# Label-conditioned low-rank projection followed by a masked state-space convolution residual

A Trainium2 kernel in raw Bass, and a series of changes to it. Each change is traced through the code, then its result is given.

For each of 32 heads the first pass multiplies the input by a shared matrix plus a label-selected low-rank term, using high and low float32r parts that ScalarE and VectorE split for TensorE. GpSimd builds the arguments of a diagonal state-space kernel, ScalarE and VectorE supply its functions, and TensorE forms the kernel in `k_ps`, a view of `turn_ps`, between two runs of heads. ScalarE copies it to `k_sb`, SP stores it to `k_pad` in DRAM and loads it back as shifted windows. The second pass convolves each head with its windows, and VectorE writes the result over `x_slot` where the position lies inside the sequence length. Every engine runs its own stream, and counting semaphores such as `x_used`, `lowst_hi2`, `k_product` and `k_out` order the buffers.

## The inputs

The reference program's inputs, by name, type and shape:

~~~text
x: float32 [128, 32, 512]
itok_B_0_2: int32 [128]
itok_B_78_3631: int32 [128]
L0_cond_W: float32 [512, 512]
L0_cond_lora_A: float32 [5, 512, 32]
L0_cond_lora_B_w: float32 [512, 32]
L1_cond_log_dt: float32 [32]
L1_cond_C: float32 [32, 64, 2]
L1_cond_log_A_real: float32 [32, 64]
L1_cond_A_imag: float32 [32, 64]
L1_cond_D: float32 [32]
~~~

## The kernel

This version passes the check below.

~~~python
from contextlib import ExitStack
import math
import concourse.bass as bass
from concourse import mybir
F32 = mybir.dt.float32
F32R = mybir.dt.float32r
BF16 = mybir.dt.bfloat16
I32 = mybir.dt.int32
ALU = mybir.AluOpType
ACT = mybir.ActivationFunctionType
AX = mybir.AxisListType
P = 128
H = 32
L = 512
CH = L // P
NLAB = 5
RANK = 32
LOW = NLAB * RANK
LORA_SCALING = 0.5
NST = 64
LB = 32
LA = L // LB
HG = P // LA
NG = H // HG
PADK = P + L
TR = 6
FIRST, TURNS = 4, 4
LAST = FIRST + TURNS * TR
HALF = L // 2
WA = L + LOW
WARM = 10
XG = 4
PIECES = [(0, slice(HALF, WA)), (0, slice(0, HALF)), (1, slice(HALF, WA)), (1, slice(0, HALF)),
          (2, slice(0, WA)), (3, slice(0, WA))]
UNROLL = 4
ACT_KGEN_HEAD = 12
DVE_KGEN_HEAD = 16
PE_KGEN_HEAD = 20
T_HEAD = H - 4
ROUND = 1.5 * 2.0 ** 23
LN2_HI = 0.693145751953125
LN2_LO = 1.42860682030941723e-6
def conditioned_residual(nc, xt, idx, wa, lora_bt, log_dt, ssm, d_skip, out):
    ctx = ExitStack()
    with ctx:
        def sb(name, shape, dt=F32):
            return ctx.enter_context(nc.sbuf_tensor(name, shape, dt))
        def ps(name, shape):
            return ctx.enter_context(nc.psum_tensor(name, shape, F32))
        def sem(name):
            return ctx.enter_context(nc.semaphore(name))
        x_all = sb("x_all", [P, H, L])
        x_slot = sb("x_slot", [P, TR, L])
        xt_hi = sb("xt_hi", [P, 2, L], F32R)
        xt_lo = sb("xt_lo", [P, 2, L], F32R)
        w_raw = sb("w_raw", [P, CH, WA])
        w_hi = sb("w_hi", [P, CH, WA], F32R)
        w_lo = sb("w_lo", [P, CH, WA], F32R)
        b_raw = sb("b_raw", [3 * RANK, L])
        b_stack = sb("b_stack", [3 * RANK, L], F32R)
        low_stack = sb("low_stack", [3 * RANK, 2, P], F32R)
        wait_mark = sb("wait_mark", [1, TR])
        low_prod = sb("low_prod", [P, 2, LOW])
        low_sel = sb("low_sel", [P, 2, RANK])
        warm = sb("warm", [P, L], BF16)
        ident = sb("ident", [P, P])
        idx_i = sb("idx_i", [P, 2], I32)
        idx_f = sb("idx_f", [P, 2])
        lab_neg = sb("lab_neg", [P, 1])
        lab_iota = sb("lab_iota", [P, NLAB, RANK])
        lab_mask = sb("lab_mask", [P, NLAB, RANK])
        l_iota = sb("l_iota", [P, L])
        len_mask = sb("len_mask", [P, L], I32)
        logs = sb("logs", [P, 2, H])
        prm = sb("prm", [P, 3, H])
        d_row = sb("d_row", [1, H])
        ex = sb("ex", [P, 2, H])
        e_k = sb("e_k", [P, 2, H])
        e_r = sb("e_r", [P, 2, H])
        e_p = sb("e_p", [P, 2, H])
        e_i = sb("e_i", [P, 2, H], I32)
        half_a = sb("half_a", [P, H])
        re_dta = sb("re_dta", [P, H])
        turns = sb("turns", [P, H])
        tmp = sb("tmp", [P, 12, H])
        recip = sb("recip", [P, H])
        ramp_b = sb("ramp_b", [P, LB])
        ramp_a = sb("ramp_a", [P, LA])
        shift = sb("shift", [P, 2])
        sign = sb("sign", [P, 1])
        NQ, NP = H * LB, H * LA
        phase = sb("phase", [P, NQ + 2 * NP + 2 * H])
        whole = sb("whole", [P, NQ + 2 * NP + 2 * H])
        mag = sb("mag", [P, NQ + NP])
        k_d = sb("k_d", [1, H, LA])
        k_one = sb("k_one", [1, HG])
        k_sb = sb("k_sb", [P, NG, HG * LB])
        zeros = sb("zeros", [H, P])
        t_raw = sb("t_raw", [P, TR, L])
        t_hi = sb("t_hi", [P, TR, L], F32R)
        t_lo = sb("t_lo", [P, TR, L], F32R)
        k_pad = nc.dram_tensor("k_pad", (H, PADK), F32).ap()
        turn_ps = ps("turn_ps", [P, 2, L])
        y_ps = [ps(f"y_ps{i}", [P, 2, L]) for i in range(2)] + [turn_ps]
        lowt_ps = ps("lowt_ps", [P, 2, L])
        xt_ps = [turn_ps[:, i, :] for i in range(2)]
        k_ps = turn_ps[:].rearrange("p b (g n) -> p (b g) n", n=HG * LB)
        y1 = [y[:, :, 0:HALF] for y in y_ps]
        low_ps = [y[:, 1, HALF:HALF + LOW] for y in y_ps]
        y2 = [y[:, 0, :] for y in y_ps]
        x_hi = [xt_hi[:, 0, :], xt_hi[:, 1, :], t_hi[:, 0, :], t_hi[:, 1, :]]
        x_lo = [xt_lo[:, 0, :], xt_lo[:, 1, :], t_lo[:, 0, :], t_lo[:, 1, :]]
        x_load = [sem(f"x_load{i}") for i in range(3)]
        x_here = sem("x_here")
        w_load = [sem(f"w_load{c}") for c in range(CH)]
        w_load_first = sem("w_load_first")
        b_load = sem("b_load")
        idx_load = sem("idx_load")
        prm_load = sem("prm_load")
        t_load = [sem(f"t_load{i}") for i in range(TR)]
        k_stored = sem("k_stored")
        zeros_stored = sem("zeros_stored")
        out_stored = [sem(f"out_stored{i}") for i in range(TR)]
        warm_zero = sem("warm_zero")
        consts = sem("consts")
        ident_zero = sem("ident_zero")
        w_plus_dve = sem("w_plus_dve")
        w_plus = sem("w_plus")
        w_split = sem("w_split")
        b_split = sem("b_split")
        hi_done = sem("hi_done")
        dve_own = sem("dve_own")
        masks = sem("masks")
        x_used = sem("x_used")
        slot_full = sem("slot_full")
        xt_done = sem("xt_done")
        xt_hi_done = sem("xt_hi_done")
        xt_lo_done = sem("xt_lo_done")
        low_done = sem("low_done")
        low_read = sem("low_read")
        sel_done = sem("sel_done")
        lowt_done = sem("lowt_done")
        lowst_hi = sem("lowst_hi")
        lowst_hi2 = sem("lowst_hi2")
        lowst_done = sem("lowst_done")
        y_done = sem("y_done")
        y_read = sem("y_read")
        pool_own = sem("pool_own")
        k_args = sem("k_args")
        k_funcs = sem("k_funcs")
        k_den = sem("k_den")
        k_recip = sem("k_recip")
        k_factors = sem("k_factors")
        k_product = sem("k_product")
        k_out = sem("k_out")
        t_hi_done = sem("t_hi_done")
        t_lo_done = sem("t_lo_done")
        block = ctx.enter_context(nc.Block())
        def f32(ap):
            return ap.bitcast(F32)
        @block.sync
        def _(sp):
            def load_x(first, last, i):
                sp.dma_start(x_all[:, first:last, :], xt[:, first:last, :]).then_inc(x_load[i % 3], 16)
            def x_arrived(first, last, i):
                sp.wait_ge(x_load[i % 3], 16 * (i // 3 + 1))
                sp.nop().then_inc(x_here, last - first)
            def load_w(c):
                w = slice(0, HALF if c == 0 else WA)
                sp.dma_start(w_raw[:, c, w], wa[c * P:(c + 1) * P, w]).then_inc(w_load[c], 16)
            loads = [(0, 1), (1, 2), (2, XG)] + [(h, h + XG) for h in range(XG, H, XG)]
            load_x(*loads[0], 0)
            c, w = PIECES[0]
            sp.dma_start(w_raw[:, c, w], wa[0:P, w]).then_inc(w_load_first, 16)
            load_w(0)
            load_x(*loads[1], 1)
            load_w(1)
            load_w(2)
            load_w(3)
            sp.dma_start(idx_i[:], idx).then_inc(idx_load, 16)
            load_x(*loads[2], 2)
            for r in range(3):
                sp.dma_start(b_raw[r * RANK:(r + 1) * RANK, :], lora_bt).then_inc(b_load, 16)
            for half in range(2):
                rows = slice(NST * half, NST * half + NST)
                sp.dma_start(logs[rows, 1, :], ssm[:, 0, :]).then_inc(prm_load, 16)
                sp.dma_start(prm[rows, :, :], ssm[:, 1:4, :]).then_inc(prm_load, 16)
            sp.dma_start(logs[:, 0, :], log_dt.rearrange("(o h) -> o h", o=1).broadcast_to([P, H]))\
                .then_inc(prm_load, 16)
            sp.dma_start(d_row[:], d_skip.rearrange("(o h) -> o h", o=1)).then_inc(prm_load, 16)
            for i, (first, last) in enumerate(loads):
                x_arrived(first, last, i)
                if i + 3 < len(loads):
                    load_x(*loads[i + 3], i + 3)
            sp.wait_ge(consts, 4)
            sp.dma_start(k_pad[:, L:PADK], zeros[:]).then_inc(zeros_stored, 16)
            sp.wait_ge(k_out, 1)
            for j in range(HG):
                rows = k_pad[j:H:HG, 0:L].rearrange("g (a b) -> a g b", b=LB)
                sp.dma_start(rows, k_sb[LA * j:LA * j + LA, :, LB * j:LB * j + LB]).then_inc(k_stored, 16)
            sp.wait_ge(k_stored, 16 * HG)
            sp.wait_ge(zeros_stored, 16)
            def load_t(k, slot):
                window = bass.AP(k_pad.tensor, k * PADK, [[1, P], [1, L]])
                sp.dma_start(t_raw[:, slot, :], window).then_inc(t_load[slot], 16)
            def store(h, slot):
                sp.wait_ge(y_read, h + H + 1)
                sp.dma_start(out[:, bass.ds(h, 1), :], x_slot[:, slot:slot + 1, :]).then_inc(out_stored[slot], 16)
            for k in range(TR):
                load_t(k, k)
            for k in range(TR, FIRST + 4):
                sp.wait_ge(t_lo_done, k - TR + 1)
                load_t(k, k % TR)
            for h in range(FIRST):
                store(h, h)
            with sp.Fori(0, TURNS) as turn:
                for u in range(TR):
                    h = turn * TR + FIRST + u
                    sp.wait_ge(t_lo_done, h - 1)
                    load_t(h + 4, (FIRST + u + 4) % TR)
                    store(h, (FIRST + u) % TR)
            for h in range(LAST, H - 1):
                store(h, h % TR)
            u = (H - 1) % TR
            for half in range(2):
                cols = slice(half * HALF, (half + 1) * HALF)
                sp.wait_ge(y_read, 2 * H + half)
                sp.dma_start(out[:, H - 1:H, cols], x_slot[:, u:u + 1, cols]).then_inc(out_stored[u], 16)
            for slot in range(TR):
                sp.wait_ge(out_stored[slot], 16 * (len(range(slot, H, TR)) + (slot == u)))
        @block.gpsimd
        def _(pool):
            own = [0]
            def step(ins):
                own[0] += 1
                ins.then_inc(pool_own, 1)
                pool.wait_ge(pool_own, own[0])
            g = nc.gpsimd
            g.memset(ident[:], 0.0).then_inc(ident_zero, 1)
            pool.wait_ge(ident_zero, 1)
            g.affine_select(out=ident[:], in_=ident[:], compare_op=ALU.not_equal, fill=1.0, base=0,
                            pattern=[[-1, P]], channel_multiplier=1).then_inc(consts, 1)
            g.iota(lab_iota[:], pattern=[[1, NLAB], [0, RANK]], base=0, channel_multiplier=0,
                   allow_small_or_imprecise_dtypes=True).then_inc(consts, 1)
            g.iota(l_iota[:], pattern=[[1, L]], base=0, channel_multiplier=0,
                   allow_small_or_imprecise_dtypes=True).then_inc(consts, 1)
            g.memset(zeros[:], 0.0).then_inc(consts, 1)
            step(g.iota(ramp_b[:], pattern=[[-1, LB]], base=LB - 1, channel_multiplier=0,
                        allow_small_or_imprecise_dtypes=True))
            step(g.iota(ramp_a[:], pattern=[[-LB, LA]], base=LB * (LA - 1), channel_multiplier=0,
                        allow_small_or_imprecise_dtypes=True))
            step(g.memset(shift[:], 0.0))
            step(g.memset(shift[0:NST, 0:1], 0.25))
            step(g.memset(shift[NST:P, 1:2], 0.25))
            step(g.memset(sign[0:NST, :], 1.0))
            step(g.memset(sign[NST:P, :], -1.0))
            step(g.memset(k_d[:], 0.0))
            step(g.memset(k_one[:], 1.0))
            for c in range(1, CH):
                d = slice(c * P, c * P + P)
                pool.wait_ge(w_load[c], 16)
                g.tensor_tensor(w_raw[:, c, d], w_raw[:, c, d], ident[:], ALU.add).then_inc(w_plus, 1)
            pool.wait_ge(prm_load, 16 * 6)
            def ts(o, i, s1, s2, op0, op1):
                step(g.tensor_scalar(o, i, s1, s2, op0, op1))
            def tt(o, a, b, op):
                step(g.tensor_tensor(o, a, b, op))
            ts(k_d[:, :, LA - 1], d_row[:], 1.0, 1.0, ALU.add, ALU.mult)
            ts(logs[:], logs[:], -87.0, 88.0, ALU.max, ALU.min)
            ts(e_k[:], logs[:], 1.0 / math.log(2.0), ROUND, ALU.mult, ALU.add)
            ts(e_k[:], e_k[:], 1.0, -ROUND, ALU.mult, ALU.add)
            ts(e_p[:], e_k[:], -LN2_HI, 0.0, ALU.mult, ALU.add)
            tt(e_r[:], logs[:], e_p[:], ALU.add)
            ts(e_p[:], e_k[:], -LN2_LO, 0.0, ALU.mult, ALU.add)
            tt(e_r[:], e_r[:], e_p[:], ALU.add)
            ts(e_p[:], e_r[:], 1.0 / math.factorial(7), 1.0 / math.factorial(6), ALU.mult, ALU.add)
            for n in range(5, -1, -1):
                tt(e_p[:], e_p[:], e_r[:], ALU.mult)
                ts(e_p[:], e_p[:], 1.0, 1.0 / math.factorial(n), ALU.mult, ALU.add)
            ts(e_i[:], e_k[:], 127.0, float(2 ** 23), ALU.add, ALU.mult)
            tt(ex[:], e_p[:], e_i[:].bitcast(F32), ALU.mult)
            dt, neg_re = ex[:, 0, :], ex[:, 1, :]
            a_im, c_re, c_im = prm[:, 0, :], prm[:, 1, :], prm[:, 2, :]
            tt(re_dta[:], dt, neg_re, ALU.mult)
            ts(re_dta[:], re_dta[:], -1.0, 0.0, ALU.mult, ALU.add)
            ts(half_a[:], re_dta[:], 0.5, 0.0, ALU.mult, ALU.add)
            tt(turns[:], a_im, dt, ALU.mult)
            ts(turns[:], turns[:], 1.0 / (2.0 * math.pi), 0.0, ALU.mult, ALU.add)
            def outer(o, v, ramp, n):
                tt(o.rearrange("p (h n) -> p h n", n=n), v.unsqueeze(2).to_broadcast([P, H, n]),
                   ramp.unsqueeze(1).to_broadcast([P, H, n]), ALU.mult)
            q_at, u_at, v_at, s_at = 0, NQ, NQ + NP, NQ + 2 * NP
            outer(phase[:, q_at:u_at], turns[:], ramp_b[:], LB)
            outer(phase[:, u_at:v_at], turns[:], ramp_a[:], LA)
            ts(phase[:, v_at:s_at], phase[:, u_at:v_at], shift[:, 1:2], 1.0, ALU.add, ALU.mult)
            ts(phase[:, q_at:v_at], phase[:, q_at:v_at], shift[:, 0:1], 1.0, ALU.add, ALU.mult)
            ts(phase[:, s_at:s_at + H], turns[:], 0.5, 0.0, ALU.mult, ALU.add)
            ts(phase[:, s_at + H:], turns[:], 1.0, 0.0, ALU.mult, ALU.add)
            ts(whole[:], phase[:], 1.0, ROUND, ALU.mult, ALU.add)
            ts(whole[:], whole[:], 1.0, -ROUND, ALU.mult, ALU.add)
            tt(phase[:], phase[:], whole[:], ALU.subtract)
            outer(mag[:, 0:NQ], re_dta[:], ramp_b[:], LB)
            outer(mag[:, NQ:NQ + NP], re_dta[:], ramp_a[:], LA)
            g.nop().then_inc(k_args, 1)
            pool.wait_ge(k_funcs, 3)
            tanh, sin_half, sin_one = half_a[:], phase[:, s_at:s_at + H], phase[:, s_at + H:]
            q = phase[:, q_at:u_at]
            u, v = phase[:, u_at:v_at], phase[:, v_at:s_at]
            T = [tmp[:, i, :] for i in range(12)]
            tt(T[0], neg_re, neg_re, ALU.mult)
            tt(T[1], a_im, a_im, ALU.mult)
            tt(T[0], T[0], T[1], ALU.add)
            ts(T[1], tanh, -1.0, 1.0, ALU.mult, ALU.add)
            own[0] += 1
            g.tensor_tensor(T[2], T[0], T[1], ALU.mult).then_inc(pool_own, 1)
            pool.wait_ge(pool_own, own[0])
            g.nop().then_inc(k_den, 1)
            ts(T[3], tanh, 1.0, 0.0, ALU.add, ALU.add)
            tt(T[4], sin_half, sin_half, ALU.mult)
            tt(T[4], T[4], T[3], ALU.mult)
            tt(T[4], tanh, T[4], ALU.subtract)
            ts(T[4], T[4], 2.0, 0.0, ALU.mult, ALU.add)
            tt(T[5], T[3], sin_one, ALU.mult)
            tt(T[6], T[5], a_im, ALU.mult)
            tt(T[7], T[4], neg_re, ALU.mult)
            tt(T[6], T[6], T[7], ALU.subtract)
            tt(T[7], T[5], neg_re, ALU.mult)
            tt(T[8], T[4], a_im, ALU.mult)
            tt(T[7], T[7], T[8], ALU.add)
            tt(T[8], c_re, T[6], ALU.mult)
            tt(T[9], c_im, T[7], ALU.mult)
            tt(T[9], T[8], T[9], ALU.add)
            tt(T[8], c_re, T[7], ALU.mult)
            tt(T[10], c_im, T[6], ALU.mult)
            tt(T[10], T[8], T[10], ALU.subtract)
            pool.wait_ge(k_recip, 1)
            ts(recip[:], recip[:], 2.0, 0.0, ALU.mult, ALU.add)
            tt(T[9], T[9], recip[:], ALU.mult)
            ts(T[9], T[9], sign[:], 1.0, ALU.mult, ALU.mult)
            tt(T[10], T[10], recip[:], ALU.mult)
            tt(q, q, mag[:, 0:NQ], ALU.mult)
            tt(u, u, mag[:, NQ:NQ + NP], ALU.mult)
            tt(v, v, mag[:, NQ:NQ + NP], ALU.mult)
            def by_head(o, i, c):
                tt(o.rearrange("p (h n) -> p h n", n=LA), i.rearrange("p (h n) -> p h n", n=LA),
                   c.unsqueeze(2).to_broadcast([P, H, LA]), ALU.mult)
            by_head(u, u, T[9])
            by_head(v, v, T[10])
            own[0] += 1
            g.tensor_tensor(u, u, v, ALU.add).then_inc(pool_own, 1)
            pool.wait_ge(pool_own, own[0])
            g.nop().then_inc(k_factors, 1)
            def split_t(k, slot):
                pool.wait_ge(t_hi_done, k + 1)
                g.tensor_tensor(t_lo[:, slot, :], t_raw[:, slot, :], f32(t_hi[:, slot, :]),
                                ALU.subtract).then_inc(t_lo_done, 1)
            with pool.Fori(0, H // TR) as turn:
                for slot in range(TR):
                    split_t(turn * TR + slot, slot)
            for k in range(H // TR * TR, H):
                split_t(k, k % TR)
        @block.scalar
        def _(act):
            s = nc.scalar
            def fill_slot(slot, head):
                s.copy(x_slot[:, slot, :], x_all[:, head, :] if isinstance(head, int)
                       else x_all[:, bass.ds(head, 1), :]).then_inc(slot_full, 1)
            def split_x_hi(h, slot):
                if isinstance(h, int) and h < 4:
                    act.wait_ge(x_load[min(h, 2)], 16)
                else:
                    act.wait_ge(x_here, h + 1)
                    act.wait_ge(x_used, h - 1)
                s.copy(x_hi[slot],
                       x_all[:, h, :] if isinstance(h, int)
                       else x_all[:, bass.ds(h, 1), :]).then_inc(xt_hi_done, 1)
            def split_x1_hi(h, slot):
                act.wait_ge(xt_done, h + 1)
                s.copy(x_hi[slot], xt_ps[slot]).then_inc(xt_hi_done, 1)
            def split_t_hi(k, slot, turn):
                act.wait_ge(t_load[slot], 16 * (turn + 1))
                s.copy(t_hi[:, slot, :], t_raw[:, slot, :]).then_inc(t_hi_done, 1)
            split_x_hi(0, 0)
            for i, (c, w) in enumerate(PIECES):
                if i == 0:
                    act.wait_ge(w_load_first, 16)
                elif i == 1:
                    act.wait_ge(w_plus_dve, 1)
                elif i == 2:
                    act.wait_ge(w_load[c], 16)
                else:
                    act.wait_ge(w_plus, c)
                s.copy(w_hi[:, c, w], w_raw[:, c, w]).then_inc(hi_done, 1)
                if i == 1:
                    split_x_hi(1, 1)
            split_x_hi(2, 2)
            split_x_hi(3, 3)
            act.wait_ge(b_load, 48)
            s.mul(b_stack[:], b_raw[:], LORA_SCALING).then_inc(hi_done, 1)
            def turned_low(h, p):
                act.wait_ge(lowt_done, h + 1)
                s.copy(low_stack[0:RANK, p, :], lowt_ps[0:RANK, p, 0:P]).then_inc(lowst_hi, 1)
                act.wait_ge(lowst_hi, h + 1)
                s.copy(low_stack[2 * RANK:3 * RANK, p, :], f32(low_stack[0:RANK, p, :]))\
                    .then_inc(lowst_hi2, 1)
            def pass1(h, p, last=False):
                turned_low(h, p)
                if last:
                    act.wait_ge(x_used, h + 1)
                    split_x1_hi(h + 2 - H, p)
                else:
                    split_x_hi(h + 2, p)
            def heads(first, last):
                with act.Fori(0, (last - first) // UNROLL) as turn:
                    for u in range(UNROLL):
                        pass1(turn * UNROLL + first + u, (first + u) % 2)
            turned_low(0, 0)
            turned_low(1, 1)
            turned_low(2, 0)
            split_x_hi(4, 0)
            pass1(3, 1)
            heads(UNROLL, ACT_KGEN_HEAD)
            act.wait_ge(k_args, 1)
            s.activation(half_a[:], half_a[:], ACT.Tanh).then_inc(k_funcs, 1)
            s.activation(mag[:], mag[:], ACT.Exp).then_inc(k_funcs, 1)
            pass1(ACT_KGEN_HEAD, 0)
            pass1(ACT_KGEN_HEAD + 1, 1)
            s.activation(phase[:], phase[:], ACT.Sin, scale=2.0 * math.pi).then_inc(k_funcs, 1)
            pass1(ACT_KGEN_HEAD + 2, 0)
            pass1(ACT_KGEN_HEAD + 3, 1)
            heads(ACT_KGEN_HEAD + UNROLL, PE_KGEN_HEAD)
            act.wait_ge(k_product, 1)
            s.copy(k_sb[:], k_ps).then_inc(k_out, 1)
            heads(PE_KGEN_HEAD, T_HEAD)
            for h in range(T_HEAD, H):
                if h > T_HEAD:
                    k = h - T_HEAD - 1
                    act.wait_ge(y_read, k + 1)
                    fill_slot(k, k)
                pass1(h, h % 2, last=h + 2 >= H)
                split_t_hi(h - T_HEAD, h - T_HEAD, 0)
            def pass2(h, u):
                act.wait_ge(y_done, h + H)
                split_x1_hi(h + 1, (u + 1) % 2)
            act.wait_ge(y_read, 4)
            fill_slot(3, 3)
            pass2(1, 1)
            fill_slot(4, 4)
            for h in range(2, FIRST):
                pass2(h, h)
                split_t_hi(h + 2, h + 2, 0)
                if h + 3 >= TR:
                    act.wait_ge(out_stored[(h + 3) % TR], 16)
                fill_slot((h + 3) % TR, h + 3)
            with act.Fori(0, TURNS) as turn:
                for u in range(TR):
                    h = turn * TR + FIRST + u
                    pass2(h, (FIRST + u) % TR)
                    split_t_hi(h + 2, u, turn + 1)
                    slot = (u + 1) % TR
                    act.wait_ge(out_stored[slot], (turn + 1 + (u + 1) // TR) * 16)
                    fill_slot(slot, h + 3)
            for h in range(LAST, H - 1):
                pass2(h, h % TR)
                if h + 2 < H:
                    split_t_hi(h + 2, (h + 2) % TR, (h + 2) // TR)
                if h + 3 < H:
                    act.wait_ge(out_stored[(h + 3) % TR], (h + 3) // TR * 16)
                    fill_slot((h + 3) % TR, h + 3)
        @block.tensor
        def _(pe):
            mm = nc.tensor.matmul
            def transposes(h, slot, ring):
                pe.wait_ge(slot_full, h + 1)
                if not (isinstance(h, int) and h < 2):
                    pe.wait_ge(xt_lo_done, h + H - 1)
                for c in range(CH):
                    last = nc.tensor.transpose(xt_ps[slot][:, c * P:(c + 1) * P], x_slot[:, ring, c * P:(c + 1) * P],
                                               ident[:])
                last.then_inc(xt_done, 1)
            def times_b(h, p, y):
                pe.wait_ge(lowst_hi2, h + 1)
                pe.wait_ge(lowst_done, h + 1)
                for bank in range(2):
                    last = mm(y_ps[y][:, bank, 0:HALF], low_stack[:, p, :],
                              b_stack[:, bank * HALF:(bank + 1) * HALF], start=False, stop=True,
                              skip_group_check=True)
                last.then_inc(y_done, 1)
            def products(p, y, bank, c):
                n = HALF if bank == 0 else WA - HALF
                o = y_ps[y][:, bank, 0:n]
                w = slice(bank * HALF, bank * HALF + n)
                hi, lo = (t[p][:, c * P:(c + 1) * P] for t in (x_hi, x_lo))
                mm(o, hi, w_hi[:, c, w], start=(c == 0), stop=False, skip_group_check=True)
                mm(o, hi, w_lo[:, c, w], start=False, stop=False, skip_group_check=True)
                return mm(o, lo, w_hi[:, c, w], start=False, stop=False, skip_group_check=True)
            def turn_low(h, p):
                pe.wait_ge(sel_done, h + 1)
                nc.tensor.transpose(lowt_ps[0:RANK, p, 0:P], low_sel[:, p, :], ident[:]).then_inc(lowt_done, 1)
            def wait_x(h):
                pe.wait_ge(xt_hi_done, h + 1)
                pe.wait_ge(xt_lo_done, h + 1)
            def pass1(h, p, slot=None, read=None, last_y=None, to_pass2=False):
                slot = p if slot is None else slot
                wait_x(h)
                pe.wait_ge(y_read, h - 1 if read is None else read)
                for c in range(CH):
                    last = products(slot, p, 1, c)
                    if c == 1:
                        times_b(h - 1, 1 - p, 1 - p if last_y is None else last_y)
                last.then_inc(low_done, 1)
                for c in range(CH - 1):
                    products(slot, p, 0, c)
                turn_low(h, p)
                products(slot, p, 0, CH - 1).then_inc(x_used, 1)
                if to_pass2:
                    transposes(h + 2 - H, p, h + 2 - H)
            def heads(first, last):
                with pe.Fori(0, (last - first) // UNROLL) as turn:
                    for u in range(UNROLL):
                        pass1(turn * UNROLL + first + u, (first + u) % 2)
            pe.wait_ge(warm_zero, 1)
            for _ in range(WARM):
                mm(lowt_ps[:, 1, :], warm[:, 0:P], warm[:], start=True, stop=True)
            y_of = (1, 0, 2)
            piece_of = ((2, 1), (4, 3), (5, 5), (6, 6))
            for h, c in ((0, 0), (1, 0), (0, 1), (1, 1), (0, 2), (1, 2), (2, 0), (2, 1), (2, 2)):
                if c == 0:
                    wait_x(h)
                pe.wait_ge(w_split, piece_of[c][1])
                products(h, y_of[h], 1, c)
                pe.wait_ge(w_split, piece_of[c][0])
                products(h, y_of[h], 0, c)
            pe.wait_ge(w_split, len(PIECES))
            for h in range(3):
                products(h, y_of[h], 1, CH - 1).then_inc(low_done, 1)
            turn_low(0, 0)
            products(0, y_of[0], 0, CH - 1).then_inc(x_used, 1)
            turn_low(1, 1)
            products(1, y_of[1], 0, CH - 1).then_inc(x_used, 1)
            pe.wait_ge(b_split, 1)
            times_b(0, 0, y_of[0])
            products(2, y_of[2], 0, CH - 1).then_inc(x_used, 1)
            times_b(1, 1, y_of[1])
            turn_low(2, 0)
            pass1(3, 1, slot=3, read=1, last_y=y_of[2])
            heads(UNROLL, PE_KGEN_HEAD)
            pe.wait_ge(k_factors, 1)
            for g in range(NG):
                pq = phase[:, NQ + g * HG * LA:NQ + (g + 1) * HG * LA]
                mm(k_ps[:, g, :], pq, phase[:, g * HG * LB:(g + 1) * HG * LB], start=True, stop=False,
                   skip_group_check=True)
                at_zero = k_ps[:, g, :].rearrange("p (h b) -> p h b", b=LB)[:, :, LB - 1]
                last = mm(at_zero, k_d[:, g * HG:(g + 1) * HG, :].rearrange("o h a -> o (h a)"),
                          k_one[:], start=False, stop=True, skip_group_check=True)
            last.then_inc(k_product, 1)
            heads(PE_KGEN_HEAD, T_HEAD)
            for h in range(T_HEAD, H):
                if h == H - 2:
                    pe.wait_ge(k_out, 1)
                pass1(h, h % 2, to_pass2=h + 2 >= H)
            def pass2(h, u, ahead=True, last_b=False):
                p = u % 2
                if ahead:
                    transposes(h + 1, 1 - p, (u + 1) % TR)
                pe.wait_ge(xt_hi_done, h + H + 1)
                pe.wait_ge(xt_lo_done, h + H + 1)
                pe.wait_ge(t_hi_done, h + 1)
                pe.wait_ge(t_lo_done, h + 1)
                pe.wait_ge(y_read, h + H - 1)
                for c in range(CH):
                    o, t, xc = y2[p][:, 0:L - c * P], slice(c * P, L), slice(c * P, (c + 1) * P)
                    mm(o, xt_hi[:, p, xc], t_hi[:, u, t], start=(c == 0), stop=False)
                    mm(o, xt_hi[:, p, xc], t_lo[:, u, t], start=False, stop=False)
                    last = mm(o, xt_lo[:, p, xc], t_hi[:, u, t], start=False, stop=(c == CH - 1))
                    if last_b and c == 0:
                        times_b(H - 1, 1, 1)
                last.then_inc(y_done, 1)
            for h in range(FIRST):
                pass2(h, h, ahead=h > 0, last_b=h == 0)
            with pe.Fori(0, TURNS) as turn:
                for u in range(TR):
                    pass2(turn * TR + FIRST + u, (FIRST + u) % TR)
            for h in range(LAST, H - 1):
                pass2(h, h % TR)
            u, p = (H - 1) % TR, (H - 1) % 2
            pe.wait_ge(xt_hi_done, 2 * H)
            pe.wait_ge(xt_lo_done, 2 * H)
            pe.wait_ge(t_hi_done, H)
            pe.wait_ge(t_lo_done, H)
            pe.wait_ge(y_read, 2 * H - 2)
            for half in range(2):
                chunks = (half + 1) * CH // 2
                for c in range(chunks):
                    m0 = (1 - half) * HALF
                    n = min(HALF, L - c * P - m0)
                    o, t = y_ps[p][:, half, 0:n], slice(c * P + m0, c * P + m0 + n)
                    xc = slice(c * P, (c + 1) * P)
                    mm(o, xt_hi[:, p, xc], t_hi[:, u, t], start=(c == 0), stop=False)
                    mm(o, xt_hi[:, p, xc], t_lo[:, u, t], start=False, stop=False)
                    last = mm(o, xt_lo[:, p, xc], t_hi[:, u, t], start=False, stop=(c == chunks - 1))
                last.then_inc(y_done, 1)
        @block.vector
        def _(dve):
            v = nc.vector
            own = [0]
            def step(ins):
                own[0] += 1
                ins.then_inc(dve_own, 1)
                dve.wait_ge(dve_own, own[0])
            def split_x_lo(h, slot):
                dve.wait_ge(xt_hi_done, h + 1)
                v.tensor_tensor(x_lo[slot], x_all[:, h, :] if isinstance(h, int) else x_all[:, bass.ds(h, 1), :],
                                f32(x_hi[slot]), ALU.subtract).then_inc(xt_lo_done, 1)
            def split_x1_lo(h, slot):
                dve.wait_ge(xt_hi_done, h + H + 1)
                v.tensor_tensor(x_lo[slot], xt_ps[slot], f32(x_hi[slot]), ALU.subtract)\
                    .then_inc(xt_lo_done, 1)
            v.memset(warm[:], 0.0).then_inc(warm_zero, 1)
            split_x_lo(0, 0)
            dve.wait_ge(consts, 1)
            dve.wait_ge(w_load[0], 16)
            v.tensor_tensor(w_raw[:, 0, 0:P], w_raw[:, 0, 0:P], ident[:], ALU.add).then_inc(w_plus_dve, 1)
            for i, (c, w) in enumerate(PIECES):
                dve.wait_ge(hi_done, i + 1)
                v.tensor_tensor(w_lo[:, c, w], w_raw[:, c, w], f32(w_hi[:, c, w]), ALU.subtract)\
                    .then_inc(w_split, 1)
                if i == 1:
                    split_x_lo(1, 1)
            split_x_lo(2, 2)
            dve.wait_ge(idx_load, 16)
            lab_f, len_f = idx_f[:, 0:1], idx_f[:, 1:2]
            step(v.tensor_copy(idx_f[:], idx_i[:]))
            step(v.tensor_scalar(lab_neg[:], lab_f, 0.0, float(NLAB), ALU.is_lt, ALU.mult))
            step(v.tensor_tensor(lab_f, lab_f, lab_neg[:], ALU.add))
            step(v.tensor_scalar(lab_f, lab_f, 0.0, float(NLAB - 1), ALU.max, ALU.min))
            dve.wait_ge(consts, 3)
            v.tensor_scalar(lab_mask[:], lab_iota[:], lab_f, None, ALU.is_equal).then_inc(masks, 1)
            split_x_lo(3, 3)
            dve.wait_ge(hi_done, len(PIECES) + 1)
            lo = slice(2 * RANK, 3 * RANK)
            v.scalar_tensor_tensor(b_stack[lo, :], b_raw[lo, :], LORA_SCALING, f32(b_stack[lo, :]),
                                   ALU.mult, ALU.subtract).then_inc(b_split, 1)
            dve.wait_ge(masks, 1)
            def take_x1(h, y):
                dve.wait_ge(y_done, h + 1)
                v.memset(wait_mark[:, y:y + 1], 0.0)
                xh = x_all[:, bass.ds(h, 1), :].rearrange("p o (b n) -> p (o b) n", b=2)
                v.tensor_copy(xh, y1[y]).then_inc(y_read, 1)
            def select_low(h, p, y):
                dve.wait_ge(low_done, h + 1)
                v.tensor_tensor(low_prod[:, p, :], low_ps[y], lab_mask[:].rearrange("p l r -> p (l r)"),
                                ALU.mult).then_inc(low_read, 1)
                dve.wait_ge(low_read, h + 1)
                v.tensor_reduce(low_sel[:, p, :], low_prod[:, p, :].rearrange("p (l r) -> p r l", l=NLAB),
                                AX.X, ALU.add).then_inc(sel_done, 1)
            def split_low(h, p):
                dve.wait_ge(lowst_hi, h + 1)
                v.tensor_tensor(low_stack[RANK:2 * RANK, p, :], lowt_ps[0:RANK, p, 0:P],
                                f32(low_stack[0:RANK, p, :]), ALU.subtract).then_inc(lowst_done, 1)
            def pass1(h, p, last=False, last_y=None):
                take_x1(h - 1, 1 - p if last_y is None else last_y)
                select_low(h, p, p)
                split_low(h, p)
                if last:
                    split_x1_lo(h + 2 - H, p)
                else:
                    split_x_lo(h + 2, p)
            def heads(first, last):
                with dve.Fori(0, (last - first) // UNROLL) as turn:
                    for u in range(UNROLL):
                        pass1(turn * UNROLL + first + u, (first + u) % 2)
            y_of = (1, 0, 2)
            select_low(0, 0, y_of[0])
            select_low(1, 1, y_of[1])
            split_low(0, 0)
            select_low(2, 0, y_of[2])
            split_low(1, 1)
            take_x1(0, y_of[0])
            split_low(2, 0)
            take_x1(1, y_of[1])
            split_x_lo(4, 0)
            v.tensor_scalar(len_mask[:], l_iota[:], len_f, None, ALU.is_lt).then_inc(masks, 1)
            pass1(3, 1, last_y=y_of[2])
            heads(UNROLL, DVE_KGEN_HEAD)
            dve.wait_ge(k_den, 1)
            v.reciprocal(recip[:], tmp[:, 2, :]).then_inc(k_recip, 1)
            heads(DVE_KGEN_HEAD, T_HEAD)
            for h in range(T_HEAD, H):
                pass1(h, h % 2, last=h + 2 >= H)
            take_x1(H - 1, 1)
            def pass2(h, u, ahead=True):
                if ahead:
                    split_x1_lo(h + 1, (u + 1) % 2)
                dve.wait_ge(y_done, h + H + 1)
                v.memset(wait_mark[:, u:u + 1], 0.0)
                dve.wait_ge(masks, 2)
                v.copy_predicated(x_slot[:, u, :], len_mask[:], y2[u % 2][:, ::-1]).then_inc(y_read, 1)
            for h in range(FIRST):
                pass2(h, h, ahead=h > 0)
            with dve.Fori(0, TURNS) as turn:
                for u in range(TR):
                    pass2(turn * TR + FIRST + u, (FIRST + u) % TR)
            for h in range(LAST, H - 1):
                pass2(h, h % TR)
            u, p = (H - 1) % TR, (H - 1) % 2
            for half in range(2):
                cols = slice(half * HALF, (half + 1) * HALF)
                dve.wait_ge(y_done, 2 * H + half)
                v.copy_predicated(x_slot[:, u, cols], len_mask[:, cols],
                                  y_ps[p][:, half, 0:HALF][:, ::-1]).then_inc(y_read, 1)
def kernel(x, itok_B_0_2, itok_B_78_3631, L0_cond_W, L0_cond_lora_A, L0_cond_lora_B_w,
           L1_cond_log_dt, L1_cond_C, L1_cond_log_A_real, L1_cond_A_imag, L1_cond_D):
    import numpy as np
    import concourse.bacc as bacc
    from concourse.bass_utils import run_bass_kernel_spmd
    C = np.asarray(L1_cond_C)
    ssm = np.stack([np.asarray(L1_cond_log_A_real).T, np.asarray(L1_cond_A_imag).T,
                    C[:, :, 0].T, C[:, :, 1].T], axis=1)
    arrays = {
        "xt": np.asarray(x).reshape(P, H, CH, P).transpose(3, 1, 2, 0).reshape(P, H, L),
        "idx": np.stack([np.asarray(itok_B_0_2), np.asarray(itok_B_78_3631)], axis=1),
        "wa": np.concatenate([np.asarray(L0_cond_W).T,
                              np.asarray(L0_cond_lora_A).transpose(1, 0, 2).reshape(L, LOW)], axis=1),
        "lora_bt": np.asarray(L0_cond_lora_B_w).T,
        "log_dt": np.asarray(L1_cond_log_dt),
        "ssm": ssm,
        "d_skip": np.asarray(L1_cond_D),
    }
    arrays = {"in_" + k: np.ascontiguousarray(v) for k, v in arrays.items()}
    nc = bacc.Bacc("TRN2", target_bir_lowering=False, num_devices=1)
    args = [nc.dram_tensor(k, v.shape, mybir.dt.from_np(v.dtype), kind="ExternalInput").ap()
            for k, v in arrays.items()]
    out = nc.dram_tensor("out_0", (P, H, L), F32, kind="ExternalOutput").ap()
    conditioned_residual(nc, *args, out)
    r = run_bass_kernel_spmd(nc, [arrays], core_ids=[0])
    return r.results[0]["out_0"]
~~~

## The check

Each version is built for the chip and then run in the instruction-level simulator with its race detector on. The run must end, and the outputs must be finite and agree with the reference within bounds. A version can fail by a data race (a PSUM bank conflict among them), a semaphore race, a deadlock, NaN or inf, wrong values, a read of memory that it has not written, or a refusal by the build. The simulator fills memory that was never written with NaN and refuses most reads of bytes that still belong to an earlier tile.

## Change 1, to the kernel above

~~~diff
--- before.py
+++ after.py
@@ -35,7 +35,7 @@
 UNROLL = 4
 ACT_KGEN_HEAD = 12
 DVE_KGEN_HEAD = 16
-PE_KGEN_HEAD = 20
+PE_KGEN_HEAD = 24
 T_HEAD = H - 4
 ROUND = 1.5 * 2.0 ** 23
 LN2_HI = 0.693145751953125
@@ -431,7 +431,8 @@
             heads(ACT_KGEN_HEAD + UNROLL, PE_KGEN_HEAD)
             act.wait_ge(k_product, 1)
             s.copy(k_sb[:], k_ps).then_inc(k_out, 1)
-            heads(PE_KGEN_HEAD, T_HEAD)
+            for h in range(PE_KGEN_HEAD, T_HEAD):
+                pass1(h, h % 2)
             for h in range(T_HEAD, H):
                 if h > T_HEAD:
                     k = h - T_HEAD - 1
@@ -554,7 +555,8 @@
                 last = mm(at_zero, k_d[:, g * HG:(g + 1) * HG, :].rearrange("o h a -> o (h a)"),
                           k_one[:], start=False, stop=True, skip_group_check=True)
             last.then_inc(k_product, 1)
-            heads(PE_KGEN_HEAD, T_HEAD)
+            for h in range(PE_KGEN_HEAD, T_HEAD):
+                pass1(h, h % 2)
             for h in range(T_HEAD, H):
                 if h == H - 2:
                     pe.wait_ge(k_out, 1)
~~~

The change moves PE_KGEN_HEAD from 20 to 24 and replaces the Fori over the heads from there to T_HEAD with a Python loop on ScalarE and TensorE. Two things are to be checked: whether the waits around k_factors, k_product and k_out form no cycle, and whether pass1 with integer heads uses the same slots and semaphore counts as the Fori form.

TensorE runs heads 4 to 23 in five trips before `pe.wait_ge(k_factors, 1)`. GpSimd raises `k_factors` after `k_funcs` 3, which ScalarE raises behind head 13, and `k_recip` 1, which VectorE raises behind head 15. Neither needs a TensorE head past 15. ScalarE's head 23 needs `lowt_done` 24 and `x_used` 24, and TensorE's `pass1` of head 23 raises both ahead of its `k_factors` wait. ScalarE then waits for `k_product`, copies, and raises `k_out` ahead of head 24. TensorE asks for `k_out` only at head 30. The edges run from `k_factors` to `k_product` to `k_out` and never back.

Both Python loops make heads 24 to 27 with p = 0, 1, 0, 1, which `(first + u) % 2` also gives for first = 24. In `split_x_hi` the heads 26 to 29 fail `h < 4`, so they take the branch of a register head: `x_here` 27 to 30, `x_used` 25 to 28. TensorE keeps `slot` at p, waits for `y_read` 23 to 26, and `times_b` waits for `lowst_hi2` and `lowst_done` 24 to 27. Every head still increments each count once.

Verdict: it passes the check.

Result: the version passed the check.

## Change 2, to the kernel above

~~~diff
--- before.py
+++ after.py
@@ -505,33 +505,33 @@
                 wait_x(h)
                 pe.wait_ge(y_read, h - 1 if read is None else read)
                 for c in range(CH):
-                    last = products(slot, p, 1, c)
-                    if c == 1:
+                    last = products(p, p, 1, c)
+                    if c == 0:
                         times_b(h - 1, 1 - p, 1 - p if last_y is None else last_y)
                 last.then_inc(low_done, 1)
                 for c in range(CH - 1):
-                    products(slot, p, 0, c)
+                    products(p, p, 0, c)
                 turn_low(h, p)
-                products(slot, p, 0, CH - 1).then_inc(x_used, 1)
+                products(p, p, 0, CH - 1).then_inc(x_used, 1)
                 if to_pass2:
                     transposes(h + 2 - H, p, h + 2 - H)
             def heads(first, last):
                 with pe.Fori(0, (last - first) // UNROLL) as turn:
                     for u in range(UNROLL):
                         pass1(turn * UNROLL + first + u, (first + u) % 2)
-            pe.wait_ge(warm_zero, 1)
-            for _ in range(WARM):
-                mm(lowt_ps[:, 1, :], warm[:, 0:P], warm[:], start=True, stop=True)
             y_of = (1, 0, 2)
-            piece_of = ((2, 1), (4, 3), (5, 5), (6, 6))
-            for h, c in ((0, 0), (1, 0), (0, 1), (1, 1), (0, 2), (1, 2), (2, 0), (2, 1), (2, 2)):
-                if c == 0:
-                    wait_x(h)
-                pe.wait_ge(w_split, piece_of[c][1])
-                products(h, y_of[h], 1, c)
-                pe.wait_ge(w_split, piece_of[c][0])
-                products(h, y_of[h], 0, c)
-            pe.wait_ge(w_split, len(PIECES))
+            pe.wait_ge(w_split, 1)
+            for c in range(CH - 1):
+                if c:
+                    pe.wait_ge(w_split, c + 2)
+                for h in range(3):
+                    if c == 0:
+                        wait_x(h)
+                    products(h, y_of[h], 1, c)
+                    if c == 0 and h == 0:
+                        pe.wait_ge(w_split, 2)
+                    products(h, y_of[h], 0, c)
+            pe.wait_ge(w_split, CH + 1)
             for h in range(3):
                 products(h, y_of[h], 1, CH - 1).then_inc(low_done, 1)
             turn_low(0, 0)
~~~

The change removes the warm-up matmuls, makes pass1 index products by p, moves times_b after chunk 0, and rewrites the first three heads' chunk loop with new w_split waits. Two things are to be checked: whether each w_split count covers every piece of w_hi and w_lo then read, and whether pass1 for head 3 reads the x_hi and x_lo slot holding that head.

`PIECES` gives chunk 0 the `w_split` counts 1 and 2, chunk 1 the counts 3 and 4, chunk 2 count 5 and chunk 3 count 6. The new waits are 1 and 2 for chunk 0, then 3, 4 and `CH + 1` = 5, each one short. `wait_x(2)`, inside the `c == 0` pass, closes the gap: it needs `xt_lo_done` 3, raised by `split_x_lo(2, 2)`, which VectorE queues behind all six subtracts. The Trainium skill's page "PSUM — Partial Sum Buffer" calls that queue strict FIFO. Chunks 1 to 3 are therefore read after their pieces.

`split_x_hi(3, 3)` and `split_x_lo(3, 3)` put head 3 in slot 3. The call `pass1(3, 1, slot=3, read=1, last_y=y_of[2])` still names it, but every `products(p, p, ...)` indexes slot 1. That slot holds head 1, and its next writer, head 5, waits for `x_used` 4, which this `pass1` raises at its end.

TensorE thus multiplies head 1 again into `y_ps[1]`, the label term included, and `take_x1` for head 3 writes that into `x_all`. Output head 3 comes from head 1's input.

Verdict: it gives wrong values.

Result: the version gave wrong values.

~~~text
output 0 (128, 32, 512): relative error 1.571e-01 (under 2e-2 is asked for); farthest at (50, 3, 342): 2.866678476333618 for -4.171390533447266
~~~

## Change 3, on top of change 1

~~~diff
--- before.py
+++ after.py
@@ -431,8 +431,7 @@
             heads(ACT_KGEN_HEAD + UNROLL, PE_KGEN_HEAD)
             act.wait_ge(k_product, 1)
             s.copy(k_sb[:], k_ps).then_inc(k_out, 1)
-            for h in range(PE_KGEN_HEAD, T_HEAD):
-                pass1(h, h % 2)
+            heads(PE_KGEN_HEAD, T_HEAD)
             for h in range(T_HEAD, H):
                 if h > T_HEAD:
                     k = h - T_HEAD - 1
~~~

The change returns ScalarE's heads from PE_KGEN_HEAD to T_HEAD to a Fori through heads, while TensorE keeps its Python loop over them. Two things are to be checked: whether split_x_hi in that Fori waits for the right x_here and x_used counts, and whether lowst_hi and lowst_hi2 reach the counts that TensorE's integer heads await.

ScalarE's `heads(PE_KGEN_HEAD, T_HEAD)` covers heads 24 to 27, one trip with u = 0 to 3 and p = 0, 1, 0, 1. `split_x_hi` receives h + 2, which is 26 to 29. These heads, of 4 and more, take the `else` branch and wait for `x_here` 27 to 30 and `x_used` 25 to 28. SP raises `x_here` to 28 with the load of heads 24 to 27 and to 32 with the last load. `x_used` 25 is raised by the last product of TensorE's head 24, the last reader of slot 0 before head 26 enters it, and the next three follow alike.

`turned_low` runs once per head, so heads 0 to 23 leave `lowst_hi` and `lowst_hi2` at 24, and the trip takes both to 28. TensorE's integer heads 25 to 28 call `times_b` for 24 to 27 and await `lowst_hi2` 25 to 28. They also await `lowst_done`, which VectorE raises after the same counts of `lowst_hi`. `turned_low` itself awaits `lowt_done` h + 1, raised in TensorE's own head h, one head ahead of that `times_b`.

Verdict: it passes the check.

Result: the version passed the check.
